# A change to a kernel

A Trainium2 kernel in raw Bass. Each change is traced through the code before it is run; then its result is given, and at the end why.

## The inputs

From the reference program:

~~~python
kernel_name = 'mk_gnn_preln_d4_gnn_r8_5c631a'
~~~

The reference program's inputs, by name, type and shape:

~~~text
x: float32 [12500, 64]
src: int32 [200000]
dst: int32 [200000]
edge_attr_64: float32 [200000, 64]
edge_weight: float32 [200000]
edge_weight_n2: float32 [200000]
L0_gnn_msg_W1: float32 [192, 64]
L0_gnn_msg_b1: float32 [64]
L0_gnn_msg_W2: float32 [64, 64]
L0_gnn_msg_b2: float32 [64]
L0_gnn_upd_W1: float32 [128, 64]
L0_gnn_upd_b1: float32 [64]
L0_gnn_upd_W2: float32 [64, 64]
L0_gnn_upd_b2: float32 [64]
L1_gnn_W: float32 [64, 64]
L1_gnn_b: float32 [64]
L1_gnn_deg_coeff: float32 [2]
L1_gnn_coeff_param: float32 [3]
L1_gnn_scale_param: float32 [1]
L2_gnn_W1_l: float32 [64, 64]
L2_gnn_b1_l: float32 [64]
L2_gnn_W1_r: float32 [64, 64]
L2_gnn_W2_l: float32 [64, 64]
L2_gnn_b2_l: float32 [64]
L2_gnn_W2_r: float32 [64, 64]
L3_gnn_attn_w: float32 [128, 1]
L3_gnn_lin_w: float32 [64, 128]
L3_gnn_lin_b: float32 [64]
~~~

## The kernel

This version passes the check below. Parts that the changes do not touch are left out, as marked.

~~~python
from contextlib import ExitStack
import concourse.bass as bass
from concourse import mybir
P = 128
D = 64
TPC = 8
CE = P * TPC
U = 8
LEAD = 4
HOTS = 4
KEPT = (2, 6)
KRING = 6
EARLY = (2, 3)
GT = 10
XG = 42
NEG = -1.0e30
BIG = 1.0e30
TOP = 96
SB = 256
TG = 30
# ... lines 21 to 23 left out
JP = TG // 2
# ... lines 25 to 33 left out
        self.sem, self.before = sem, 0
    def at(self, g):
        return self.before + g + 1
def gnn_kernel(nc, a, out):
    N, E = a["x"].shape[0], a["src"].shape[0]
    def loop(eng, start, end):
        return nc.Fori(start, end, engines=bass.OrderedEngineSet([eng.engine]), hint_back_edge=True)
    C = -(-E // CE)
    NG = -(-(N + P) // (2 * P * GT)) * 2
    NT = NG * GT
    NPAD = NT * P
# ... lines 45 to 49 left out
    NGR = -(-E // GE)
    NSB = -(-N // SB)
    TWICE_G = NGR * GE - E
    assert NGR % 2 and NSB % 2 and NSB // 2 == 24 and E >= GE
    with ExitStack() as ctx:
        def sb(name, shape, dt=F32):
            return ctx.enter_context(nc.sbuf_tensor(name, shape, dt))
        def sem(name):
            return ctx.enter_context(nc.semaphore(name))
# ... lines 59 to 73 left out
        soft = dram("soft", (NPAD, D + 2))
        kept_chunks = [c for c in range(C - 1) if c % U in KEPT]
        kept_rows = dram("kept_rows", (len(kept_chunks), P, TPC * D))
        soft_dst = dram("soft_dst", (NPAD, 1))
        X = sb("X", [P, NT, D])
        acc = sb("acc", [P, NPAD])
# ... lines 80 to 82 left out
        base_i = sb("base_i", [1, C], I32)
        rounds_i = sb("rounds_i", [1, 1], I32)
        ident = sb("ident", [P, P])
# ... lines 86 to 88 left out
        small = sb("small", [P, 32])
# ... lines 90 to 93 left out
        cmax = sb("cmax", [P, NSB])
        rounds2_i = sb("rounds2_i", [1, 1], I32)
        rounds3_i = sb("rounds3_i", [1, 1], I32)
        rebuild3_i = sb("rebuild3_i", [1, 1], I32)
        rebuild_i = sb("rebuild_i", [1, 1], I32)
        upper = sb("upper", [P, P], BF16)
        select = sb("select", [P, 2 * TG], BF16)
        before_j = sb("before_j", [TG, TG], BF16)
        ones30 = sb("ones30", [TG, P], BF16)
# ... lines 103 to 108 stand in the diff
        w_msg2 = sb("w_msg2", [D + 1, D])
        w_msg2T = sb("w_msg2T", [D, D + 1])
        w_fold = sb("w_fold", [D + 1, D + 1])
        w_upd2 = sb("w_upd2", [D + 1, D])
        w_att = sb("w_att", [D + 1, D])
        w_r1 = sb("w_r1", [D + 1, D])
        w_l1 = sb("w_l1", [D, D])
        w_r2 = sb("w_r2", [D + 1, D])
# ... lines 117 to 122 left out
        ps = ctx.enter_context(nc.psum_tensor("ps", [P, 8, 512], F32))
# ... lines 124 to 127 left out
        def hold(eng):
            eng.sem_inc(s_held, 1)
        def bc(v, shape):
            return v.broadcast_to(shape)
# ... lines 132 to 138 left out
        def by_edge(v, lo, n):
            return v[lo:lo + n * CE].rearrange("(c p j) -> p c j", p=P, j=TPC)
        s_z = sem("zeroed")
        with nc.Block() as block:
            W1, U1 = a["L0_gnn_msg_W1"], a["L0_gnn_upd_W1"]
            loads += [
                (X[:, 0:FULL, :], a["x"][0:FULL * P].rearrange("(t p) d -> p t d", p=P)),
                (X[0:TAIL, FULL, :], a["x"][FULL * P:N]),
# ... lines 147 to 168 left out
            def _(sp):
                sp.wait_ge(s_z, 4)
# ... lines 171 to 174 left out
            def _(act):
                act.wait_ge(s_z, 4)
                with nc.allow_non_contiguous_dma("columns of small weights"):
# ... lines 178 to 182 left out
            def _(pool):
                pool.memset(ident[:], 0.0).then_inc(s_i, 1)
                pool.memset(lower[:], 1.0).then_inc(s_i, 1)
                pool.iota(iota_f[:], [[1, P]], base=0, channel_multiplier=0, allow_small_or_imprecise_dtypes=True).then_inc(s_i, 1)
                pool.iota(trash[:], [[1, 1]], base=N, channel_multiplier=1, allow_small_or_imprecise_dtypes=True).then_inc(s_i, 1)
                pool.wait_ge(s_i, 4)
                pool.affine_select(out=ident[:], in_=ident[:], compare_op=ALU.not_equal, fill=1.0, base=0,
# ... lines 190 to 206 left out
            def _(dve):
                dve.memset(X[:, FULL:NT, :], 0.0).then_inc(s_z, 1)
                dve.memset(w_in[D:D + 1, 0:D], 0.0).then_inc(s_z, 1)
                dve.memset(w_own[D:D + 1, D:D + 2], 0.0).then_inc(s_z, 1)
                dve.memset(w_edge[:], 0.0).then_inc(s_z, 1)
                dve.memset(w_hm[:], 0.0).then_inc(s_z, 1)
                dve.memset(w_fold[:, D:D + 1], 0.0).then_inc(s_z, 1)
                dve.wait_ge(s_z, 6)
                dve.memset(w_hm[D:D + 1, D:D + 1], 1.0).then_inc(s_z, 1)
                dve.memset(w_fold[D:D + 1, D:D + 1], 1.0).then_inc(s_z, 1)
# ... lines 217 to 227 stand in the diff
        outs = [0, 0]
        keepN = keep[:].rearrange("p (t d) -> p t d", d=D)
        psT = ps[0:D, 0:3, :].rearrange("p b q -> p (b q)")
        SPAN, PB = 66, 7
        parts = [(b, PB * b, min(PB, GT - PB * b)) for b in range(-(-GT // PB))]
        FIRST, SECOND = 3, 5
        def tiles_of(b, n, lo, hi):
            return ps[:, b, 0:n * SPAN].rearrange("p (t m) -> p t m", m=SPAN)[:, :, lo:hi]
        def each(v, n=GT):
            return v.rearrange("p (t o) -> p t o", o=1).broadcast_to([P, n, D])
# ... lines 238 to 250 left out
        def phase(name, take, plan, rows, early=None, counting=None):
            with ExitStack() as scratch:
                used = []
                def pair(n, shape):
                    return [scratch.enter_context(nc.sbuf_tensor(f"{name}_{n}{k}", shape, F32)) for k in range(2)]
# ... lines 256 to 258 left out
                zN, zT, rN = (pair("zN", [P, GT, D]), pair("zT", [D + 1, GT * P]), pair("rN", [P, GT, D + 1])) if take == "msg" else (None,) * 3
                tN = pair("tN", [P, GT, D]) if take in (None, "sage1", "sage2", "soft") else None
                tS = pair("tS", [P, GT, 1])
                rest = rN if take == "msg" else xc
# ... lines 263 to 278 left out
                def store(k):
                    table, buf, cols, step, _ = rows[k]
                    def f(sp, g, s, turn):
                        after(sp, step, g)
                        hold(sp)
                        with nc.allow_non_contiguous_dma("a column of scores"):
                            sp.dma_start(node_rows(table, g), group_of(T, g)[:, :, 0:cols] if buf == "T" else src_of[buf][s][:, :, 0:cols]).then_inc(out_sem[k][s], 16)
# ... lines 286 to 530 left out
                if take in ("prop", "sage1", "sage2"):
                    @block.gpsimd
                    def _(pool):
                        for g in range(NG):
                            nodes = slice(g * (GT * P), (g + 1) * (GT * P))
                            if take != "prop":
                                after(pool, "sums", g)
                            done(pool.memset(acc[0:TOP, nodes], 0.0), "zeroed")
                            if take == "sage2":
                                done(pool.memset(acc[TOP:TOP + 1, nodes], NEG), "no_max")
            for k in range(len(rows)):
# ... lines 542 to 546 left out
        gathered = [sem(f"gathered{k}") for k in range(U)]
# ... lines 548 to 551 left out
        def zero_records():
            half = REC0 + 3300
            with nc.Block() as block:
                @block.vector
                def _(dve):
                    dve.memset(acc[:, REC0:half], 0.0).then_inc(s_acc0, 1)
                @block.gpsimd
                def _(pool):
                    pool.memset(acc[:, half:REC1], 0.0).then_inc(s_acc0, 1)
                    pool.memset(acc[:, DST0:DST1], 0.0).then_inc(s_acc0, 1)
        def move_bases(dve, to_start):
            if to_start:
                dve.tensor_copy(base_bc[:], base0[:]).then_inc(s_next, 1)
            else:
                dve.tensor_scalar(base_bc[:], base_bc[:], float(P), float(N), ALU.add, ALU.min).then_inc(s_next, 1)
            dve.drain()
# ... lines 568 to 574 stand in the diff
                kept_in = {h: scope.enter_context(nc.semaphore(f"{name}_kept{h}")) for h in kept}
                def buf(n, shape, dt=F32, k=2):
                    return [scope.enter_context(nc.sbuf_tensor(f"{name}_{n}{i}", shape, dt)) for i in range(k)]
# ... lines 578 to 584 stand in the diff
                    B[n] = buf(n, shape, dt, k)
                load_inc = 16 * ((win_table is not None) + edges)
                with nc.Block() as block:
                    @block.vector
                    def _(dve):
                        if "msg" in B:
                            for m in B["msg"]:
                                dve.memset(m[:, :, D:D + 1], 1.0).then_inc(s_const, 1)
                            n_const[0] += len(B["msg"])
                            dve.wait_ge(s_const, n_const[0])
                        move_bases(dve, True)
                rounds = nc.values_load(rounds_i[0:1, 0:1], min_val=1, max_val=NT)
                with nc.Fori(0, rounds) as r:
                    def at(c, back=0):
                        return c + (1 + U - back)
                    def chunks(eng, *stages):
                        def iteration(i, k, hi):
                            for lag, body in stages:
                                s = k - lag
                                if s < hi and not (isinstance(i, int) and i * U + s < 0):
                                    body((i * U) + s, s % U, i + (s // U + 1), isinstance(i, int) and i * U + s == C - 1)
                        for k in range(U):
                            iteration(0, k, U)
                        with loop(eng, 1, C // U) as i:
                            for k in range(U):
                                iteration(i, k, U)
                        for k in range(C % U + max(lag for lag, _ in stages)):
                            iteration(C // U, k, C % U)
                    def wait_gather(eng, h, turn):
                        if h in kept:
# ... lines 615 to 617 left out
                    def wait_loads(eng, h, turn):
                        eng.wait_ge(loaded[h % 2], turn * (U // 2 * load_inc) + (h // 2 + 1 - U // 2) * load_inc)
                    K = dict(S=S, B=B, at=at, rows_user=rows_user, oh_user=oh_user, wait_gather=wait_gather, wait_loads=wait_loads, chunks=chunks)
                    def run(eng, key):
                        chunks(eng, *[(lag, lambda c, h, turn, last, f=f: f(K, eng, c, h, turn)) for lag, f in programs[key]])
                    def gather(eng, c, h, turn):
                        if h in kept:
                            return
                        eng.wait_ge(S[rows_user], at(c, U))
                        eng.wait_ge(S["idx"], at(c))
                        hold(eng)
                        for j in range(TPC):
                            if j and j % 2 == 0:
                                user, back = paces[j // 2 - 1]
                                if not (isinstance(c, int) and at(c, back) <= 0):
                                    eng.wait_ge(S[user], at(c, back))
                                    hold(eng)
                            gather_tile(eng, h, j)
                    def gather_tile(eng, h, j):
                        eng.indirect_dma_start(B["G"][h][:, j, :], None, src_table, bass.IndirectOffsetOnAxis(
                            ap=B["idx"][h][:, j:j + 1], axis=0)).then_inc(gathered[h], 16)
                    with nc.Block() as block:
                        if load_inc:
                            @block.sync
                            def _(sp):
                                def body(c, h, turn, last):
                                    b = h % 2
                                    if win_table is not None:
                                        first = sp.value_load(base_i[0:1, bass.ds(c, 1)], min_val=0, max_val=N)
# ... lines 647 to 653 stand in the diff
                                        lo = E - CE if last else c * CE
                                        rows = a["edge_attr_64"][bass.ds(lo, CE), :].rearrange("(p j) d -> p j d", j=TPC)
                                        sp.dma_start(B["edge"][b][:], rows).then_inc(loaded[b], 16)
                                def load_kept(c, h, turn, last):
                                    if h in kept:
                                        sp.wait_ge(S[rows_user], at(c, U))
                                        hold(sp)
                                        q = (turn + -1) * len(kept) + kept.index(h)
                                        sp.dma_start(B["G"][h][:].rearrange("p j d -> p (j d)"), kept_rows[bass.ds(q, 1)].rearrange("o p n -> p (o n)")).then_inc(kept_in[h], 16)
# ... lines 663 to 667 left out
                        def _(dve):
                            for s in S.values():
                                dve.sem_inc(s, U)
                            run(dve, "dve")
                            dve.wait_ge(S[last_stage], at(C - 1))
# ... lines 673 to 679 left out
                    with nc.Block() as block:
                        @block.gpsimd
                        def _(eng):
                            landed = [(k not in kept) * (C // U + (k < C % U)) * (16 * TPC) for k in range(U)]
# ... lines 684 to 688 left out
                        def _(sp):
                            for s in [*S.values(), *loaded, *kept_in.values(), s_held]:
# ... lines 691 to 693 left out
        def wide(v, m):
            return v.rearrange("p (j o) -> p j o", o=1).broadcast_to([P, TPC, m])
        iota_all = iota_f[:].rearrange("p (o n) -> p o n", o=1).broadcast_to([P, TPC, P])
        banks = lambda b: ps[:, b:b + 2, :].rearrange("p b q -> p (b q)").rearrange("p (j n) -> p j n", n=P)
        def one_hot(K, dve, c, h, turn):
            S, B, at, b = K["S"], K["B"], K["at"], h % 2
            dve.tensor_scalar(B["drel"][b][:], cols_of(dstf, c), base_bc[:, bass.ds(c, 1)], None, ALU.subtract).then_inc(S["drel"], 1)
            dve.wait_ge(S[K["oh_user"]], at(c, HOTS))
            dve.wait_ge(S["drel"], at(c))
            dve.tensor_tensor(B["OH"][h % HOTS][:], iota_all, wide(B["drel"][b][:], P), ALU.is_equal).then_inc(S["oh"], 1)
        def copy_indices(K, act, c, h, turn):
            S, B, at = K["S"], K["B"], K["at"]
            act.wait_ge(S[K["rows_user"]], at(c, U))
            hold(act)
            act.activation(B["idx"][h][:], cols_of(srci, c), ACT.Copy).then_inc(S["idx"], 1)
        def turn_one_hot(K, pe, c, h, turn):
            S, B, at, b = K["S"], K["B"], K["at"], h % 2
            pe.wait_ge(S["oh"], at(c))
            pe.wait_ge(S["oht"], at(c, 1))
            for j in range(TPC):
                ins = pe.transpose(banks(0)[:, j, :], B["OH"][h % HOTS][:, j, :], ident[:])
            ins.then_inc(S["oh_turned"], 1)
        def take_one_hot(K, act, c, h, turn, user):
            S, B, at, b = K["S"], K["B"], K["at"], h % 2
            act.wait_ge(S["oh_turned"], at(c))
            act.wait_ge(S[user], at(c, 2))
            act.activation(B["OHT"][b][:], banks(0), ACT.Copy).then_inc(S["oht"], 1)
        def sum_by_node(K, pe, rows, m, c, h):
            S, B, at = K["S"], K["B"], K["at"]
            pe.wait_ge(S["acc"], at(c, 2))
            for j in range(TPC):
                ins = pe.matmul(ps[0:m, 6 + h % 2, 0:P], rows(j), B["OH"][h % HOTS][:, j, :], start=(j == 0), stop=(j == TPC - 1))
            ins.then_inc(S["sums"], 1)
        def add_sums(K, dve, m, c, h):
            S, at = K["S"], K["at"]
            first = dve.value_load(base_i[0:1, bass.ds(c, 1)], min_val=0, max_val=N)
            dve.wait_ge(S["sums"], at(c))
            dve.wait_ge(S["acc"], at(c, 1))
            w = acc[0:m, bass.ds(first, P)]
            dve.tensor_tensor(w, w, ps[0:m, 6 + h % 2, 0:P], ALU.add).then_inc(S["acc"], 1)
        def msg_dve_split(K, dve, c, h, turn):
# ... lines 735 to 738 left out
            dve.tensor_copy(hi, B["win"][b][:]).then_inc(S["wp_hi"], 1)
            dve.wait_ge(S["wp_hi"], at(c))
            dve.tensor_tensor(B["wrest"][b][:], B["win"][b][:], hi, ALU.subtract).then_inc(S["wp_rest"], 1)
# ... lines 742 to 744 left out
            dve.tensor_tensor(lo, B["wrest"][b][:], mid, ALU.subtract).then_inc(S["wp_lo"], 1)
        def msg_dve(K, dve, c, h, turn):
            S, B, at, b = K["S"], K["B"], K["at"], h % 2
            dve.wait_ge(S["pre"], at(c))
            dve.wait_ge(S["sums"], at(c, 2))
            K["wait_gather"](dve, h, turn)
            dve.tensor_tensor(B["msg"][b][:, :, 0:D], ps[:, 4 + b, :].rearrange("p (j d) -> p j d", d=D), B["G"][h][:], ALU.add).then_inc(S["summed"], 1)
        def msg_dve_add(K, dve, c, h, turn):
            add_sums(K, dve, D + 1, c, h)
        def msg_act_prep(K, act, c, h, turn):
# ... lines 755 to 757 left out
            act.activation(B["edgeT"][b][:], banks(2)[:, 0:TPC // 2, :], ACT.Copy).then_inc(S["edgeT"], 1)
        def msg_act(K, act, c, h, turn):
            S, B, at, b = K["S"], K["B"], K["at"], h % 2
            act.wait_ge(S["summed"], at(c))
            act.activation(B["msg"][b][:, :, 0:D], B["msg"][b][:, :, 0:D], ACT.Relu).then_inc(S["msg"], 1)
# ... lines 763 to 771 left out
        def msg_pe(K, pe, c, h, turn):
            S, B, at, b = K["S"], K["B"], K["at"], h % 2
            pe.wait_ge(S["edgeT"], at(c))
            pe.wait_ge(S["oht"], at(c))
# ... lines 776 to 784 left out
        def msg_pe_sum(K, pe, c, h, turn):
            S, B, at, b = K["S"], K["B"], K["at"], h % 2
            pe.wait_ge(S["msg"], at(c))
# ... lines 788 to 811 left out
        def group_setup():
            with ExitStack() as scope:
                def buf(n, shape, dt=F32):
                    return scope.enter_context(nc.sbuf_tensor("g_" + n, shape, dt))
                src_i, dst_i, ew, ew2, dst = g_src_i, g_dst_i, g_ew, g_ew2, g_dst
                src, blk, part, soft_p = (buf(n, [P, NGR, TG]) for n in ("src", "blk", "part", "softplus"))
# ... lines 818 to 820 left out
                with nc.Block() as block:
# ... lines 822 to 829 left out
                    def _(dve):
# ... lines 831 to 833 left out
                        dve.scalar_tensor_tensor(soft_p[:], ew2, -1.0, ew2, ALU.mult, ALU.min).then_inc(plus, 1)
# ... lines 835 to 837 left out
                        dve.tensor_scalar(part[:], src[:], 1.0 / SB, 0.5 / SB - 0.5, ALU.mult, ALU.add).then_inc(made, 1)
                        dve.wait_ge(made, 3)
                        dve.tensor_scalar(blk[:], part[:], ROUND, ROUND, ALU.add, ALU.subtract).then_inc(made, 1)
# ... lines 841 to 844 left out
                        dve.tensor_scalar(recs[:, :, 1, :], part[:], 1.0, None, ALU.add).then_inc(made, 1)
# ... lines 846 to 854 left out
                        dve.tensor_tensor(ew, ew, part[:], ALU.mult).then_inc(weighed, 1)
# ... lines 856 to 862 left out
                        dve.tensor_tensor(recs[:, :, 4, :], ew, recs[:, :, 3, :], ALU.subtract).then_inc(weighed, 1)
# ... lines 864 to 882 left out
                    def _(act):
                        act.wait_ge(plus, 1)
                        act.activation(soft_p[:], soft_p[:], ACT.Exp).then_inc(plus, 1)
                        act.wait_ge(plus, 2)
                        act.activation(soft_p[:], soft_p[:], ACT.Ln, bias=small[:, 1:2]).then_inc(plus, 1)
# ... lines 888 to 905 left out
        def clear_beside(pool):
            for lo, hi in ((0, REC0), (REC1 + TPC * D, KEPT0), (KEPT0 + 3 * TPC * D, DST0), (DST1 + 2 * TPC * D, NPAD)):
                pool.memset(acc[:, lo:hi], 0.0).then_inc(s_acc0, 1)
        def finish_kept(pool):
# ... lines 910 to 914 left out
            pool.memset(acc[:, REC1:REC1 + TPC * D], 0.0).then_inc(s_acc0, 1)
            pool.memset(acc[:, DST1:DST1 + 2 * TPC * D], 0.0).then_inc(s_acc0, 1)
            pool.memset(acc[:, KEPT0:KEPT0 + 3 * TPC * D], 0.0).then_inc(s_acc0, 1)
            pool.inc_swdge_sem(gathered[0:KRING], [n * (16 * TPC) for n in count], mode="sub")
        def build_slots(name, groups, depth, final):
            with ExitStack() as scope:
# ... lines 921 to 923 left out
                loaded = [scope.enter_context(nc.semaphore(f"{name}_loaded{k}")) for k in range(depth)]
                left = [scope.enter_context(nc.semaphore(f"{name}_left{k}")) for k in range(depth)]
                def buf(n, shape, dt=F32, k=depth):
                    return [scope.enter_context(nc.sbuf_tensor(f"{name}_{n}{i}", shape, dt)) for i in range(k)]
# ... lines 928 to 932 left out
                oh, carry, totS = buf("oh", [P, JP, NSB, 2], BF16), buf("carry", [TG, JP, NSB, 2], BF16), buf("totS", [TG, NSB, 2], BF16)
# ... lines 934 to 936 left out
                cols, ids, rows = buf("cols", [P, 2, NSB]), buf("ids", [P, 2 * NSB], BF16), buf("rows", [2 * NSB, P], BF16)
# ... lines 938 to 941 left out
                def at(g, back=0):
                    return g + (1 + depth - back)
# ... lines 944 to 961 left out
                def sp_body(sp, g, b, turn):
                    sp.wait_ge(S["fields"], at(g, depth))
                    hold(sp)
                    sp.dma_start(recb[b][:].rearrange("p k j -> p (k j)"), rec_b[bass.ds(g, 1)].rearrange("o p n -> p (o n)")).then_inc(loaded[b], 16)
                    sp.dma_start(recf[b][:], rec_f[bass.ds(g, 1)].rearrange("o p n -> p (o n)")).then_inc(loaded[b], 16)
                def sp_store(sp, g, b, turn):
                    sp.wait_ge(S["rows"], at(g))
                    sp.wait_ge(S["base"], at(g))
                    hold(sp)
                    sp.dma_start(srow[bass.ds(g, 1)].rearrange("o (s n) -> (o s) n", n=P), rows[b][0:NSB, :]).then_inc(left[b], 16)
                    sp.dma_start(pair_rows[:, 0, bass.ds(g * P, P)], rows[b][0:NSB, :]).then_inc(left[b], 16)
                    sp.dma_start(pair_rows[:, 1, bass.ds(g * P, P)], rows[b][NSB:2 * NSB, :]).then_inc(left[b], 16)
                    sp.dma_start(dcol[bass.ds(g, 1)].rearrange("o p n -> p (o n)"), cols[b][:, 0, :]).then_inc(left[b], 16)
                    sp.dma_start(bcol[:, bass.ds(g * NSB, NSB)], cols[b][:, 1, :]).then_inc(left[b], 16)
                def dve_body(dve, g, b, turn):
# ... lines 977 to 981 left out
                    else:
                        field, target = lambda k: recb[b][:, k, :], recf[b][:]
                        dve.wait_ge(loaded[b], (turn + 1) * 32)
                    dve.tensor_tensor(oh[b][:], iota_s[:], over_s(field(0), NSB), ALU.is_equal).then_inc(S["oh"], 1)
                    dve.tensor_scalar(dlo[b][:], target, gbase[:, bass.ds(g, 1)], -1.0, ALU.subtract, ALU.subtract).then_inc(S["dlo"], 1)
                    dve.tensor_scalar(t[b][:, 0, :], target, gbase[:, bass.ds(g, 1)], SB / 2 - 0.5, ALU.subtract, ALU.subtract).then_inc(S["off"], 1)
                    dve.wait_ge(S["routed"], at(g, depth))
                    dve.wait_ge(S["oh"], at(g))
# ... lines 990 to 993 left out
                    dve.tensor_tensor(carry[b][:], over_j(totS[b][:]), over_s(before_j[:], NSB), ALU.mult).then_inc(S["carry"], 1)
# ... lines 995 to 998 left out
                    dve.tensor_tensor(t[b][:, 1, :], t[b][:, 0, :], t[b][:, 0, :], ALU.mult).then_inc(S["inside"], 1)
                    dve.wait_ge(S["cnt"], at(g))
                    dve.tensor_tensor(flat(prod[b][:]).rearrange("p (k n) -> p k n", n=NB), ps[:, 1:4, 0:NB], flat(oh[b][:]).rearrange("p (k n) -> p k n", n=NB),
                                      ALU.mult).then_inc(S["prod"], 1)
                    dve.tensor_tensor(cmax[:], cmax[:], ps[:, 7, 256:256 + NSB], ALU.max).then_inc(S["most"], 1)
# ... lines 1004 to 1006 left out
                    dve.tensor_scalar(t[b][:, 3, :], t[b][:, 2, :], gstate[:, 2:3], -1.0, ALU.subtract, ALU.subtract).then_inc(S["late"], 1)
# ... lines 1008 to 1176 left out
        STEPS, BATCH, RING = NSB // 2 + 1, 5, 5
# ... lines 1178 to 1181 left out
        def att_slots():
            with ExitStack() as scope:
# ... lines 1184 to 1194 left out
                with nc.Fori(0, rounds) as r:
                    with ExitStack() as inner:
                        def buf(n, shape, dt=F32, k=2):
                            return [inner.enter_context(nc.sbuf_tensor(f"att_{n}{i}", shape, dt)) for i in range(k)]
                        near = acc[:, 0:WIN // 2].bitcast(BF16).rearrange("p (g h k d) -> p g h k d", g=NGR, h=2, k=3)
                        left = acc[:, WIN // 2:NPAD]
                        RW = 2 * PC * P
                        rows = [left[:, k * (RW // 2):(k + 1) * (RW // 2)].bitcast(BF16).rearrange("p (f n) -> p f n", f=2) for k in range(2)]
# ... lines 1203 to 1210 left out
                        def sp_load(sp, i, s):
# ... lines 1212 to 1215 left out
                            if isinstance(i, int) and i == 0 and s < QS:
                                for g in range(q * PC, q * PC + m):
                                    first = sp.value_load(gbase_i[0:1, g:g + 1], min_val=0, max_val=N)
# ... lines 1219 to 1257 left out
                        def dve_v(dve, i, s):
# ... lines 1259 to 1262 left out
                            dve.tensor_tensor(V[s % 4][:, 0:m, :], C_[s % 4][:, 0:m, 0:D], w, ALU.mult).then_inc(S["v"], 1)
                        def dve_rest(dve, i, s):
# ... lines 1265 to 1267 left out
                            dve.tensor_tensor(v, v, Vp[s % 4][:, 0:m, 0:D], ALU.subtract).then_inc(S["rest"], 1)
                        def dve_lo(dve, i, s):
                            b, q, n, m = place(i, s)
                            dve.wait_ge(S["mid"], n + 1)
                            dve.tensor_tensor(Vp[s % 4][:, 0:m, 2 * D:3 * D], V[s % 4][:, 0:m, :], Vp[s % 4][:, 0:m, D:2 * D], ALU.subtract).then_inc(S["lo"], 1)
# ... lines 1273 to 1284 left out
                        def dve_dot(dve, i, s):
# ... lines 1286 to 1290 left out
                            dve.tensor_tensor(prod[:, 0:m, :], ps[:, s % 2, 0:m * W65].rearrange("p (c d) -> p c d", d=W65), C_[s % 4][:, 0:m, :], ALU.mult).then_inc(S["prod"], 1)
# ... lines 1292 to 1295 left out
                        def dve_weight(dve, i, s):
# ... lines 1297 to 1305 left out
                            dve.tensor_tensor(t[:, 3, 0:w], t[:, 1, 0:w], t[:, 2, 0:w], ALU.mult).then_inc(S["sim"], 1)
                            dve.wait_ge(S["sim"], p + 1)
                            dve.scalar_tensor_tensor(t[:, 4, 0:w], t[:, 3, 0:w], 0.0, mine[:, 0, :], ALU.max, ALU.mult).then_inc(S["pos"], 1)
                            dve.scalar_tensor_tensor(t[:, 5, 0:w], t[:, 3, 0:w], 0.0, mine[:, 1, :], ALU.min, ALU.mult).then_inc(S["neg"], 1)
# ... lines 1310 to 1391 left out
        def slot_sums(name):
            with ExitStack() as scope:
# ... lines 1394 to 1408 left out
                with nc.Fori(0, rounds) as r:
                    with ExitStack() as inner:
                        def buf(n, shape, dt=F32, k=2):
                            return [inner.enter_context(nc.sbuf_tensor(f"{name}_{n}{i}", shape, dt)) for i in range(k)]
                        rows, ohT = buf("rows", [P, 2 * BATCH * P], BF16, RING), buf("ohT", [P, 2, 2 * BATCH * P], BF16)
# ... lines 1414 to 1416 left out
                        G, red = buf("G", [P, 2, 3 * D], BF16, RING), buf("red", [P, 2, D])
# ... lines 1418 to 1420 left out
                        def sp_load(sp, i, s):
# ... lines 1422 to 1426 left out
                            if q % BATCH == 0:
# ... lines 1428 to 1430 left out
                                sp.dma_start(rows[ring][:, 0:w], srow[bass.ds(g, 1), 2 * q * P:2 * q * P + w].broadcast_to([P, w])).then_inc(rows_in[ring], 16)
# ... lines 1432 to 1454 left out
                        def dve_add(dve, i, s):
# ... lines 1456 to 1458 left out
                            first = dve.value_load(gbase_i[0:1, bass.ds(g, 1)], min_val=0, max_val=N)
# ... lines 1460 to 1470 left out
                        def dve_chunk(dve, i, s):
# ... lines 1472 to 1475 left out
                            dve.tensor_scalar(chunk_off[k][:], chunk_dst[:, bass.ds(n, 1), :].rearrange("p o j -> p (o j)"), base_bc[:, bass.ds(n + (C - XG), 1)], None, ALU.subtract).then_inc(S["coff"], 1)
# ... lines 1477 to 1480 left out
                        def dve_chunk_add(dve, i, s):
# ... lines 1482 to 1484 left out
                            first = dve.value_load(base_i[0:1, bass.ds(n + (C - XG), 1)], min_val=0, max_val=N)
# ... lines 1486 to 1504 left out
                        def act_take(act, i, s):
# ... lines 1506 to 1508 left out
                            act.activation(G[s % RING][:, 0:m, :], ps[:, s % RING, 0:m * 3 * D].rearrange("p (c n) -> p c n", c=m), ACT.Copy).then_inc(S["taken"], 1)
# ... lines 1510 to 1532 left out
                        def pe_turn(pe, i, s):
# ... lines 1534 to 1539 left out
                            hold(pe)
                            for half in range(2):
                                ins = pe.transpose(ps[0:D, 7, half * P:(half + 1) * P], red[s // STEPS][:, half, :], ident[:])
                            ins.then_inc(S["turned"], 1)
                        with nc.Block() as block:
                            @block.sync
                            def _(sp):
                                with nc.allow_non_contiguous_dma("rows for every partition"):
# ... lines 1548 to 1571 left out
                                for s in [*S.values(), *rows_in, *cols_in, s_held]:
                                    sp.sem_clear(s)
                    build_slots(name + "_next", rebuild, 1, False)
        def soft_act_prep(K, act, c, h, turn):
            S, B, at, b = K["S"], K["B"], K["at"], h % 2
            act.wait_ge(S["oh_turned"], at(c))
            act.wait_ge(S["top"], at(c, 2))
            act.activation(B["pen"][b][:], banks(0), ACT.Identity, bias=small[:, 8:9], scale=BIG)
            act.wait_ge(S["spread"], at(c, 2))
# ... lines 1581 to 1647 stand in the diff
            sp2 = ps[:, 4, 0:2 * TPC].rearrange("p (j k) -> p k j", k=2)
            K["wait_gather"](dve, h, turn)
            dve.wait_ge(S["spread"], at(c))
            dve.tensor_tensor(e[:, 0], G[:, :, D + 1], sp2[:, 0], ALU.add).then_inc(S["e1"], 1)
            dve.wait_ge(S["e1"], at(c))
            dve.scalar_tensor_tensor(e[:, 1], e[:, 0], 0.01, e[:, 0], ALU.mult, ALU.max).then_inc(S["e2"], 1)
            dve.wait_ge(S["e2"], at(c))
            dve.tensor_tensor(e[:, 2], e[:, 1], sp2[:, 1], ALU.subtract).then_inc(S["e3"], 1)
            dve.wait_ge(S["e3"], at(c))
            dve.tensor_scalar(e[:, 3], e[:, 2], 0.0, None, ALU.min).then_inc(S["e4"], 1)
        def soft_dve_msg(K, dve, c, h, turn):
            S, B, at, b = K["S"], K["B"], K["at"], h % 2
            dve.wait_ge(S["ex"], at(c))
            dve.wait_ge(S["sums"], at(c, 2))
            dve.tensor_tensor(B["msg"][b][:], B["G"][h][:, :, 0:D + 1], wide(B["e"][b][:, 4], D + 1), ALU.mult).then_inc(S["msg"], 1)
        def soft_dve_add(K, dve, c, h, turn):
            S, B, at, b = K["S"], K["B"], K["at"], h % 2
# ... lines 1665 to 1681 stand in the diff
                sp.dma_start(dst, src).then_inc(ld_index, 16)
        counts = ExitStack()
        count_s = counts.enter_context(nc.sbuf_tensor("count_s", [P, JP, NSB, 2], BF16))
        count_slot = counts.enter_context(nc.sbuf_tensor("count_slot", [P, JP, P, 2], BF16))
        s_counted = sem("counted")
        def count_tiles(pool):
            pool.iota(count_s[:], [[0, JP], [1, NSB], [0, 2]], base=0, channel_multiplier=0, allow_small_or_imprecise_dtypes=True).then_inc(s_counted, 1)
            pool.iota(count_slot[:], [[0, JP], [1, P], [0, 2]], base=1, channel_multiplier=0, allow_small_or_imprecise_dtypes=True).then_inc(s_counted, 1)
# ... lines 1690 to 1694 left out
        work = acc[:, 4 * C * TPC:]
# ... lines 1696 to 1700 left out
        with nc.Block() as block:
# ... lines 1702 to 1716 left out
            def _(dve):
# ... lines 1718 to 1724 left out
                dve.scalar_tensor_tensor(coef[:, 7:8], coef[:, 6:7], -1.0, coef[:, 6:7], ALU.mult, ALU.min).then_inc(c_v, 1)
                dve.tensor_reduce(coef[:, 8:9], coef[:, 2:5], AX, ALU.max).then_inc(c_v, 1)
                dve.wait_ge(c_v, 6)
                dve.tensor_scalar(coef[:, 2:5], coef[:, 2:5], coef[:, 8:9], None, ALU.subtract).then_inc(c_v, 1)
# ... lines 1729 to 1734 left out
                dve.tensor_scalar(coef[:, 10:13], coef[:, 10:13], coef[:, 9:10], coef[:, 6:7], ALU.mult, ALU.mult).then_inc(c_v, 1)
# ... lines 1736 to 1750 left out
                dve.tensor_tensor(hi_bc, hi_bc, base_bc[:], ALU.subtract).then_inc(c_v, 1)
                dve.tensor_copy(base0[:], base_bc[:])
                dve.tensor_copy(base_i[:], base_bc[0:1, :]).then_inc(c_v, 1)
                dve.wait_ge(c_v, 26)
                dve.tensor_reduce(small[:, 6:7], hi_bc, AX, ALU.max).then_inc(c_v, 1)
                dve.tensor_scalar(lim, iota_f[:, 0:NT], float(P), None, ALU.mult).then_inc(c_v, 1)
                dve.wait_ge(c_v, 28)
                dve.tensor_scalar(lim, lim, small[:, 6:7], None, ALU.is_le).then_inc(c_v, 1)
                dve.wait_ge(c_v, 29)
                dve.tensor_reduce(small[:, 7:8], lim, AX, ALU.add).then_inc(c_v, 1)
                dve.wait_ge(c_v, 30)
                dve.tensor_copy(rounds_i[:], small[0:1, 7:8]).then_inc(c_v, 1)
                dve.wait_ge(c_v, 31)
            @block.scalar
            def _(act):
                act.wait_ge(c_v, 7)
                act.activation(coef[:, 10:13], coef[:, 2:5], ACT.Exp).then_inc(c_a, 1)
                act.activation(coef[:, 7:8], coef[:, 7:8], ACT.Exp).then_inc(c_a, 1)
                act.wait_ge(c_a, 2)
                act.activation(coef[:, 7:8], coef[:, 7:8], ACT.Ln, bias=small[:, 1:2]).then_inc(c_a, 1)
            @block.tensor
            def _(pe):
# ... lines 1773 to 1777 left out
                pe.transpose(ps[0:D, 6, 0:D], w_lin[:, D:2 * D], ident[0:D, 0:D]).then_inc(c_p, 1)
# ... lines 1779 to 1787 left out
        edge_pass("msg", "drel oh idx oh_turned oht edge_turned edgeT wp_hi wp_rest wp_mid wp_lo pre summed msg sums acc", msg_src, D,
# ... lines 1789 to 1792 left out
                  rows_user="summed", win_user="wp_rest", win_table=msg_dst, wcols=D, edges=True, oht=BF16, kept=KEPT,
                  paces=(("sums", U), ("oh_turned", U - 3), ("pre", U - 2)))
# ... lines 1795 to 1797 left out
        phase("after_msg", "msg", {"v": [(4, "rest"), (2, "xc"), (1, "z"), (2, "var"), (2, "h"), (3, "wh"), (1, "x_msg"), (3, "norm2"), (4, "lo")],
                                   "a": [(2, "square"), (2, "std"), (0, "sums"), (2, "hT"), (1, "zT"), (4, "mid"), (3, "wh_square"), (3, "norm"), (3, "hi")],
# ... lines 1800 to 1806 left out
        first_edge = XG * GE - (C - XG) * CE
        whole, part = first_edge // CE, first_edge % CE // TPC
        assert XG % 2 == 0 and 0 <= first_edge and whole < XG and part % 32 == 0
        s_chunks, s_masked = sem("chunk_columns"), sem("chunks_masked")
        with nc.Block() as block:
# ... lines 1812 to 1817 left out
            def _(dve):
                dve.tensor_copy(chunk_iota[:], iota_f[:].rearrange("p (o n t) -> p o n t", o=1, t=1).broadcast_to([P, TPC // 2, P, 2])).then_inc(s_masked, 1)
# ... lines 1820 to 1822 left out
                if part:
                    dve.memset(chunk_dst[0:part, whole, :], -4.0 * P).then_inc(s_masked, 1)
# ... lines 1825 to 1829 left out
        phase("after_sage1", "sage1", {"v": [(1, "mean"), (2, "rest"), (2, "own"), (2, "lo")], "a": [(0, "sums"), (1, "hi"), (2, "mid"), (1, "hT")],
# ... lines 1831 to 1837 left out
        again = sem("edge_columns_again")
        with nc.Block() as block:
            @block.sync
            def _(sp):
                sp.dma_start(dstf[:].rearrange("p c j -> p (c j)"), dst_kept[:]).then_inc(again, 16)
                sp.dma_start(srci[:].rearrange("p c j -> p (c j)"), src_kept[:]).then_inc(again, 16)
                sp.wait_ge(again, 32)
        phase("after_sage2", "sage2", {"v": [(1, "mean"), (2, "xc"), (2, "var"), (3, "scores"), (2, "h")],
# ... lines 1846 to 1860 stand in the diff
        with nc.Block() as block:
            @block.sync
            def _(sp):
                sp.dma_start(out[0:FULL * P].rearrange("(t p) d -> p t d", p=P), X[:, 0:FULL, :]).then_inc(s_out, 16)
                sp.dma_start(out[FULL * P:N], X[0:TAIL, FULL, :]).then_inc(s_out, 16)
                sp.wait_ge(s_out, 32)
def kernel(**inputs):
    import numpy as _np
# ... lines 1869 to 1881 left out
~~~

## The check

Each version is built for the chip and then run in the instruction-level simulator with its race detector on. The run must end, and the outputs must be finite and agree with the reference within bounds. A version can fail by a data race, a semaphore race, a deadlock, NaN or inf, wrong values, a read of memory that it has not written, or a refusal by the build. The simulator fills memory that was never written with NaN and refuses most reads of bytes that still belong to an earlier tile. The race detector takes semaphore waits and drains, with what follows from them, as order. Queue order serves between TensorE's matmuls and transposes, except in the row-tile case below; on another engine it does not order a compute instruction's write after an earlier compute instruction's read, whatever the distance. It also counts as data races, when nothing orders them, two engines on one PSUM bank and 32-partition quadrant, reads included; two matmuls from different row tiles of one tiling mode into one bank and quadrant; and two Pool instructions in which different Q7 cores both read or both write the same 16 partitions, the cores being counted from each operand's start partition. A wait on an engine's compute instruction covers its earlier compute instructions. Most reads of SBUF or PSUM bytes last written under another tensor's name are refused, padding included.

## Change 1, to the kernel above

~~~diff
--- before.py
+++ after.py
@@ -103,6 +103,7 @@
         ident_b = sb("ident_b", [P, P], BF16)
         iota256 = sb("iota256", [P, SB], BF16)
         iota_p1 = sb("iota_p1", [P, 2])
+        ones65 = sb("ones65", [1, D + 1])
         w_in = sb("w_in", [D + 1, 3 * D])
         w_edge = sb("w_edge", [2 * D, 2 * D])
         w_upd1 = sb("w_upd1", [D, D])
@@ -217,11 +218,12 @@
                 dve.memset(small[:, 0:1], 1.0e-5).then_inc(s_z, 1)
                 dve.memset(small[:, 1:2], 1.0).then_inc(s_z, 1)
                 dve.memset(small[:, 8:9], -BIG).then_inc(s_z, 1)
+                dve.memset(ones65[:], 1.0).then_inc(s_z, 1)
                 dve.wait_ge(s_i, 6)
                 dve.tensor_copy(ident_b[:], ident[:]).then_inc(s_z, 1)
                 dve.memset(gstate[:], 0.0).then_inc(s_z, 1)
                 dve.memset(cmax[:], 0.0).then_inc(s_z, 1)
-                dve.wait_ge(s_z, 14)
+                dve.wait_ge(s_z, 15)
         steps = {}
         s_ones = sem("ones_row")
         out_sem = [[sem(f"rows_out{k}_{s}") for s in range(2)] for k in range(2)]
@@ -568,7 +570,7 @@
             dve.tensor_copy(base_i[:], base_bc[0:1, :]).then_inc(s_next, 1)
             dve.drain()
         def edge_pass(name, stages, src_table, cols, bufs, programs, rows_user, oh_user="sums", win_user="pre",
-                      last_stage="acc", win_table=None, wcols=0, edges=False, oht=F32, kept=(), paces=()):
+                      last_stage="acc", win_table=None, wcols=0, wroom=0, edges=False, oht=F32, kept=(), paces=()):
             with ExitStack() as scope:
                 S = {n: scope.enter_context(nc.semaphore(f"{name}_{n}")) for n in stages.split()}
                 loaded = [scope.enter_context(nc.semaphore(f"{name}_loaded{k}")) for k in range(2)]
@@ -578,7 +580,7 @@
                 B = {"G": buf("G", [P, TPC, cols], k=U), "idx": buf("idx", [P, TPC], I32, k=U),
                      "OH": buf("OH", [P, TPC, P], k=HOTS), "drel": buf("drel", [P, TPC])}
                 if win_table is not None:
-                    B["win"], B["OHT"] = buf("win", [P, wcols]), buf("OHT", [P, TPC, P], oht)
+                    B["win"], B["OHT"] = buf("win", [P, wcols + wroom]), buf("OHT", [P, TPC, P], oht)
                 if edges:
                     B["edge"] = buf("edge", [P, TPC, D])
                 for n, shape, dt, k in bufs:
@@ -647,7 +649,7 @@
                                         sp.wait_ge(S[win_user], at(c, 2))
                                         hold(sp)
                                         with nc.allow_non_contiguous_dma("a window's column"):
-                                            sp.dma_start(B["win"][b][:], win_table[bass.ds(first, P), 0:wcols]).then_inc(loaded[b], 16)
+                                            sp.dma_start(B["win"][b][:, 0:wcols], win_table[bass.ds(first, P), 0:wcols]).then_inc(loaded[b], 16)
                                     if edges:
                                         sp.wait_ge(S["edge_turned"], at(c, 2))
                                         hold(sp)
@@ -1581,67 +1583,68 @@
             act.activation(B["OHT"][b][:], banks(0), ACT.Copy).then_inc(S["oht"], 1)
         def soft_act_ratio(K, act, c, h, turn):
             S, B, at, b = K["S"], K["B"], K["at"], h % 2
-            act.wait_ge(S["em"], at(c))
-            act.activation(B["Q"][b][:, 0:TOP], B["q"][b][:, 7:8].broadcast_to([P, TOP]), ACT.Exp).then_inc(S["ratio"], 1)
+            act.wait_ge(S["less"], at(c))
+            act.activation(B["ab"][b][:], B["ab"][b][:], ACT.Exp).then_inc(S["ratio"], 1)
         def soft_act_ex(K, act, c, h, turn):
             S, B, at, b = K["S"], K["B"], K["at"], h % 2
             act.wait_ge(S["e4"], at(c))
             act.activation(B["e"][b][:, 4], B["e"][b][:, 3], ACT.Exp).then_inc(S["ex"], 1)
         def soft_pe_spread(K, pe, c, h, turn):
             S, B, at, b = K["S"], K["B"], K["at"], h % 2
-            pe.wait_ge(S["em"], at(c))
+            pe.wait_ge(S["peak"], at(c))
             pe.wait_ge(S["oht"], at(c))
             pe.wait_ge(S["e3"], at(c, 1))
             for j in range(TPC):
-                ins = pe.matmul(ps[:, 4, 2 * j:2 * j + 2], B["OHT"][b][:, j, :], B["em"][b][:], start=True, stop=True)
+                ins = pe.matmul(ps[:, 4, 2 * j:2 * j + 2], B["OHT"][b][:, j, :], B["win"][b][:], start=True, stop=True)
             ins.then_inc(S["spread"], 1)
+        def soft_pe_peaks(K, pe, c, h, turn):
+            S, B, at, b = K["S"], K["B"], K["at"], h % 2
+            pe.wait_ge(S["peak"], at(c))
+            pe.wait_ge(S["top_row"], at(c, 1))
+            pe.matmul(ps[0:TOP + 1, 5, b * P:(b + 1) * P], B["win"][b][:, 1:2].broadcast_to([P, TOP + 1]), ident[:], start=True, stop=True).then_inc(S["peaks"], 1)
         def soft_pe_scores(K, pe, c, h, turn):
             S, B, at, b = K["S"], K["B"], K["at"], h % 2
             K["wait_gather"](pe, h, turn)
             pe.wait_ge(S["top"], at(c, 1))
             for j in range(TPC):
-                pe.transpose(banks(2)[:, j, :], B["G"][h][:, j, D + 1:D + 2].broadcast_to([P, P]), ident[:])
-            pe.wait_ge(S["mrow"], at(c))
-            pe.wait_ge(S["top_row"], at(c, 1))
-            pe.matmul(ps[:, 5, 2 * P:2 * P + 1], B["mrow"][b][:], small[0:1, 1:2], start=True, stop=True).then_inc(S["old"], 1)
-        def soft_pe_rows(K, pe, c, h, turn):
+                ins = pe.transpose(banks(2)[:, j, :], B["G"][h][:, j, D + 1:D + 2].broadcast_to([P, P]), ident[:])
+            ins.then_inc(S["scores"], 1)
+        def ratios(b):
+            return ps[0:D + 1, 6 + b, P:3 * P]
+        def soft_pe_ratio(K, pe, c, h, turn):
             S, B, at, b = K["S"], K["B"], K["at"], h % 2
             pe.wait_ge(S["ratio"], at(c))
-            pe.wait_ge(S["scaled"], at(c, 2))
-            pe.matmul(ps[0:TOP + 1, 5, b * P:(b + 1) * P], B["Q"][b][:], ident[:], start=True, stop=True).then_inc(S["rows"], 1)
+            pe.wait_ge(S["acc"], at(c, 2))
+            pe.matmul(ratios(b), ones65[:], B["ab"][b][:], start=True, stop=True).then_inc(S["rows"], 1)
         def soft_pe_sum(K, pe, c, h, turn):
             pe.wait_ge(K["S"]["msg"], K["at"](c))
             sum_by_node(K, pe, lambda j: K["B"]["msg"][h % 2][:, j, :], D + 1, c, h)
-        def soft_dve_old(K, dve, c, h, turn):
-            S, B, at, b = K["S"], K["B"], K["at"], h % 2
-            first = dve.value_load(base_i[0:1, bass.ds(c, 1)], min_val=0, max_val=N)
-            dve.wait_ge(S["top_row"], at(c, 1))
-            dve.wait_ge(S["old"], at(c, 2))
-            hold(dve)
-            dve.tensor_copy(B["mrow"][b][:], acc[TOP:TOP + 1, bass.ds(first, P)]).then_inc(S["mrow"], 1)
         def soft_dve_top(K, dve, c, h, turn):
             S, B, at, b = K["S"], K["B"], K["at"], h % 2
-            q, em, t_dst = B["q"][b], B["em"][b], B["win"][b]
-            dve.wait_ge(S["old"], at(c))
+            q, win = B["q"][b], B["win"][b]
+            dve.wait_ge(S["scores"], at(c))
             dve.wait_ge(S["oht"], at(c))
             hold(dve)
             dve.tensor_tensor_reduce(B["junk"][0][:], two_banks(2), B["pen"][b].rearrange("p j n -> p (j n)"), 1.0, NEG, ALU.add, ALU.max,
-                                     q[:, 2:3]).then_inc(S["top"], 1)
-            dve.tensor_copy(q[:, 0:1], ps[:, 5, 2 * P:2 * P + 1])
+                                     q[:, 0:1]).then_inc(S["top"], 1)
+            K["wait_loads"](dve, h, turn)
             dve.wait_ge(S["top"], at(c))
-            dve.tensor_tensor(q[:, 1:2], ps[:, 5, 2 * P:2 * P + 1], q[:, 2:3], ALU.max).then_inc(S["new"], 1)
-            K["wait_loads"](dve, h, turn)
-            dve.wait_ge(S["new"], at(c))
+            dve.tensor_tensor(q[:, 1:2], q[:, 0:1], win[:, 0:1], ALU.add).then_inc(S["u"], 1)
+            dve.wait_ge(S["u"], at(c))
+            dve.scalar_tensor_tensor(win[:, 1:2], q[:, 1:2], 0.01, q[:, 1:2], ALU.mult, ALU.max).then_inc(S["peak"], 1)
+        def soft_dve_row(K, dve, c, h, turn):
+            S, B, at, b = K["S"], K["B"], K["at"], h % 2
+            first = dve.value_load(base_i[0:1, bass.ds(c, 1)], min_val=0, max_val=N)
+            best, peaks = acc[TOP:TOP + 1, bass.ds(first, P)], ps[TOP:TOP + 1, 5, b * P:(b + 1) * P]
+            dve.wait_ge(S["peaks"], at(c))
+            dve.wait_ge(S["top_row"], at(c, 1))
+            hold(dve)
+            dve.tensor_tensor(B["apart"][b][:], best, peaks, ALU.subtract).then_inc(S["apart"], 1)
+            dve.tensor_tensor(best, best, peaks, ALU.max).then_inc(S["top_row"], 1)
+            dve.wait_ge(S["apart"], at(c))
             dve.wait_ge(S["rows"], at(c, 2))
-            dve.tensor_copy(B["Q"][b][:, TOP:TOP + 1], q[:, 1:2])
-            dve.tensor_scalar(q[:, 3:5], q[:, 0:2], t_dst[:, 0:1], None, ALU.add).then_inc(S["u"], 1)
-            dve.wait_ge(S["u"], at(c))
-            dve.scalar_tensor_tensor(q[:, 5:7], q[:, 3:5], 0.01, q[:, 3:5], ALU.mult, ALU.max).then_inc(S["l"], 1)
-            dve.wait_ge(S["l"], at(c))
-            dve.wait_ge(S["spread"], at(c, 2))
-            dve.tensor_tensor(q[:, 7:8], q[:, 5:6], q[:, 6:7], ALU.subtract)
-            dve.tensor_copy(em[:, 0:1], t_dst[:, 0:1])
-            dve.tensor_copy(em[:, 1:2], q[:, 6:7]).then_inc(S["em"], 1)
+            dve.tensor_scalar(B["ab"][b][0:1, 0:P], B["apart"][b][:], 0.0, None, ALU.min)
+            dve.tensor_scalar(B["ab"][b][0:1, P:2 * P], B["apart"][b][:], -1.0, 0.0, ALU.mult, ALU.min).then_inc(S["less"], 1)
         def soft_dve_score(K, dve, c, h, turn):
             S, B, at, b = K["S"], K["B"], K["at"], h % 2
             e, G = B["e"][b], B["G"][h]
@@ -1665,17 +1668,13 @@
             first = dve.value_load(base_i[0:1, bass.ds(c, 1)], min_val=0, max_val=N)
             w = acc[0:D + 1, bass.ds(first, P)]
             dve.wait_ge(S["rows"], at(c))
+            dve.wait_ge(S["sums"], at(c))
             dve.wait_ge(S["acc"], at(c, 1))
-            dve.tensor_tensor(w, w, ps[0:D + 1, 5, b * P:(b + 1) * P], ALU.mult).then_inc(S["scaled"], 1)
-            dve.wait_ge(S["sums"], at(c))
+            dve.tensor_tensor(w, w, ratios(b)[:, 0:P], ALU.mult).then_inc(S["scaled"], 1)
+            dve.tensor_tensor(B["part"][b][:], ps[0:D + 1, 6 + b, 0:P], ratios(b)[:, P:2 * P], ALU.mult).then_inc(S["part"], 1)
             dve.wait_ge(S["scaled"], at(c))
-            dve.tensor_tensor(w, w, ps[0:D + 1, 6 + b, 0:P], ALU.add).then_inc(S["acc"], 1)
-        def soft_dve_row(K, dve, c, h, turn):
-            S, B, at, b = K["S"], K["B"], K["at"], h % 2
-            first = dve.value_load(base_i[0:1, bass.ds(c, 1)], min_val=0, max_val=N)
-            dve.wait_ge(S["rows"], at(c))
-            hold(dve)
-            dve.tensor_copy(acc[TOP:TOP + 1, bass.ds(first, P)], ps[TOP:TOP + 1, 5, b * P:(b + 1) * P]).then_inc(S["top_row"], 1)
+            dve.wait_ge(S["part"], at(c))
+            dve.tensor_tensor(w, w, B["part"][b][:], ALU.add).then_inc(S["acc"], 1)
         two_banks = lambda b: ps[:, b:b + 2, :].rearrange("p b q -> p (b q)")
         def load_indices(sp):
             for dst, src in index_loads:
@@ -1846,15 +1845,14 @@
                                        "a": [(0, "sums"), (2, "square"), (2, "std"), (2, "hT")],
                                        "p": [(1, "mean"), (3, "own"), (2, "turned")]},
               [(soft, "hN", D + 2, "row", 3), (soft_dst, "tS", 1, "row", 3)])
-        edge_pass("soft", "drel oh idx oh_turned oht mrow old top new u l em ratio spread rows e1 e2 e3 e4 ex msg scaled top_row sums acc",
+        edge_pass("soft", "drel oh idx oh_turned oht scores top u peak peaks apart top_row less ratio rows spread e1 e2 e3 e4 ex msg scaled part sums acc",
                   soft, D + 2,
-                  [("msg", [P, TPC, D + 1], F32, 2), ("q", [P, 8], F32, 2), ("e", [P, 5, TPC], F32, 2), ("em", [P, 2], F32, 2),
-                   ("mrow", [1, P], F32, 2), ("Q", [P, TOP + 1], F32, 2), ("pen", [P, TPC, P], F32, 2), ("junk", [P, CE], F32, 1)],
-                  {"dve": [(LEAD + 1, soft_dve_old), (LEAD, one_hot), (LEAD + 2, soft_dve_score), (LEAD + 1, soft_dve_top), (LEAD + 2, soft_dve_msg),
-                           (LEAD + 3, soft_dve_add), (LEAD + 1, soft_dve_row)],
-                   "act": [(0, copy_indices), (LEAD + 2, soft_act_ex), (LEAD, soft_act_prep), (LEAD + 1, soft_act_ratio)],
-                   "pe": [(LEAD + 2, soft_pe_spread), (LEAD + 1, soft_pe_scores), (LEAD, turn_one_hot), (LEAD + 3, soft_pe_sum), (LEAD + 1, soft_pe_rows)]},
-                  rows_user="msg", win_user="em", win_table=soft_dst, wcols=1, paces=(("spread", U - 2), ("oh_turned", U - 4), ("sums", U - 1)))
+                  [("msg", [P, TPC, D + 1], F32, 2), ("q", [P, 2], F32, 2), ("e", [P, 5, TPC], F32, 2), ("apart", [1, P], F32, 2),
+                   ("ab", [1, 2 * P], F32, 2), ("part", [D + 1, P], F32, 2), ("pen", [P, TPC, P], F32, 2), ("junk", [P, CE], F32, 1)],
+                  {"dve": [(LEAD, one_hot), (LEAD + 2, soft_dve_score), (LEAD + 1, soft_dve_top), (LEAD + 2, soft_dve_row), (LEAD + 2, soft_dve_msg), (LEAD + 3, soft_dve_add)],
+                   "act": [(0, copy_indices), (LEAD + 2, soft_act_ex), (LEAD, soft_act_prep), (LEAD + 2, soft_act_ratio)],
+                   "pe": [(LEAD + 2, soft_pe_spread), (LEAD + 2, soft_pe_peaks), (LEAD + 1, soft_pe_scores), (LEAD, turn_one_hot), (LEAD + 3, soft_pe_ratio), (LEAD + 3, soft_pe_sum)]},
+                  rows_user="msg", win_user="peaks", win_table=soft_dst, wcols=1, wroom=1, paces=(("spread", U - 2), ("oh_turned", U - 4), ("sums", U - 1)))
         edge_cols.close()
         phase("leave", "soft", {"v": [(1, "soft")], "a": [(0, "sums")], "p": [(1, "mean")]}, [])
         s_out = sem("out")
~~~

### Trace

1. Hunks in order.
- A `ones65` row `[1, 65]` is added.
- Its memset is added, and the last `s_z` wait goes from 14 to 15.
- `edge_pass` gets `wroom`. `win` becomes `[P, wcols + wroom]`, and the window DMA writes only `[:, 0:wcols]`.
- The soft stages are rewritten. `soft_pe_peaks` uses bank 5 and `soft_pe_ratio` uses columns P:3P of banks 6 and 7. `soft_dve_row` holds the running maximum in `acc[TOP]`, and `soft_act_ratio` works on `ab`.
- `soft_dve_add` now scales the old sum and the chunk's sum, through `part`.
- The stage list, buffers, lags and `win_user="peaks"` change.

2. `ones65`. One more `then_inc(s_z, 1)` goes with one more in the final wait. The early `dve.wait_ge(s_z, 6)` stands before the new line. The row is written in the first block, long before the soft pass, so its bytes and the count are sound.

3. `win`. In the soft pass it is `[P, 2]`: column 0 comes from the DMA and column 1 from the DVE. `soft_pe_spread(c)` reads both after `peak(c)`, and `peak(c)` follows `wait_loads`. Could the DMA for c overwrite the window while spread(c-2) reads it? It waits for `peaks` at(c, 2), and the peaks matmul for c-2 stands behind spread(c-2) on PE. The wait covers it. For the DVE's write of column 1, top(c) waits `scores(c)`. PE issues spread(c-1) and peaks(c-1) before scores(c), so the older readers are finished. For msg, `wroom=0` leaves the slice whole.

4. Values. For a node without an edge in the chunk, top is about -1e30 and peak is max(-1e28, -1e30) = -1e28. In the first chunk best = -1e30, so apart is about -9.9e29. The factors are exp(-9.9e29) = 0 on a zero sum and exp(0) = 1 on a zero chunk. For a node with a finite best, apart = 1e28, and the factors are 1 and 0. With a first real peak after -1e28, the factors are 0 and 1. The spread peak is that of the chunk, and the second factor rescales it to the new maximum. The arithmetic stays finite and is the online softmax.

5. Bank 5. PE writes peaks(c) after `top_row(c-1)`, and that increment covers the earlier apart instruction, so both DVE readers of bank 5 are done. The DVE reads after `peaks(c)`. No collision is possible there.

6. Banks 6 and 7. For c = 10, `ratios(0)` is bank 6, columns 128:384, and the sums use columns 0:128. Both wait for `acc` at(c, 2), the end of chunk 8. The start flag of the sum matmul clears bits, not data, and the ratio matmul was a single complete group, so its numbers survive. The DVE waits for both `rows` and `sums` before reading bank 6. This is ordered.

7. Deadlock? At trip k PE runs spread(k-6), peaks(k-6), scores(k-5), turn(k-4), ratio(k-7), sum(k-7). DVE runs one_hot(k-4), score(k-6), top(k-5), row(k-6), msg(k-6), add(k-7). Spread(k-6) needs peak(k-6), made in trip k-1. Row(k-6) needs peaks(k-6), which stands before scores(k-5), and rows(k-8), finished a trip earlier. ACT's ratio(k-6) follows prep(k-4), which needs turn(k-4), top(k-6) and spread(k-6). PE's ratio(k-7) uses ACT work of the previous trip. First trips pass through the U offset. No cycle appears.

8. `ab` and `apart`. `ab[b]` is rewritten after `rows(c-2)`, so PE has read it. ACT reads after `less(c)`, whose increment on the second writer covers the first. `apart[b]` is rewritten two chunks later, after `top_row(c-1)`. Were the two reads of `apart` from c-2 finished? The row stage of c-1 is followed by `add(c-2)`, which waits `rows(c-2)`; that follows ratio(c-2) and `less(c-2)`. Closed.

9. `best` in `soft_dve_row`. The first instruction, `tensor_tensor(B["apart"][b][:], best, peaks, ALU.subtract)`, reads `acc[96, first:first+128]`. The very next, `tensor_tensor(best, best, peaks, ALU.max)`, writes the same bytes. Does anything order that write after the read? `wait_ge(S["apart"], at(c))` stands after the max, not before it. The waits before the subtract concern peaks(c) and top_row(c-1), neither of which follows the subtract. `hold(dve)` is a semaphore increment by the sequencer, standing before both, and no drain lies between. The check states that queue order on an engine other than TensorE does not order a write after an earlier read, whatever the distance. For c = 0 the subtract reads and the max writes the same row with nothing between, and so for every chunk.

10. Is the pair perhaps one that kept code also has? In the coefficient block, `tensor_reduce` reads `coef[:, 2:5]` and `dve.wait_ge(c_v, 6)` comes before the subtract that overwrites it, so there the order is explicit. The removed `soft_dve_old` read the row and `soft_dve_row` wrote it only after `rows`, which followed mrow, PE and the rest. That chain is gone.

11. Other places. In `soft_dve_add`, `w` is scaled, `part` is built from PSUM, and both are waited for before the add. `part[b]` is rewritten after `acc(c-1)`. Operands: the DVE takes one PSUM input in each of subtract, max and scale. The `part` product takes two PSUM inputs: `ps[0:D + 1, 6 + b, 0:P]` and `ratios(b)[:, P:2 * P]`. The Trainium skill's PSUM page says a VectorE instruction may take at most one tensor input from PSUM, the second being read as zeros. That is a second fault: either the build refuses it, or chunk sums become zero.

12. Weighing. Two faults stand: the unordered write of `best` after its read, and two PSUM tensor inputs in one DVE instruction. The skill describes the latter as running on the chip with zeros and no error, which does not show a refusal by the builder; a refusal would come first if there is one. The unordered pair comes at the first soft chunk's row stage, ahead of that chunk's `part` product. The forecast is a data race, with a build refusal as the main alternative.

Verdict before the run: it fails with a data race (chance of passing: 4 in 100).

### Result

The version was refused by the build.

~~~text
AssertionError: tensor_tensor: in0 and in1 cannot both be in PSUM; an instruction reads at most one non-scalar input from PSUM (copy one to SBUF first)
  line 609, in chunks: iteration(0, k, U)
  line 607, in iteration: body((i * U) + s, s % U, i + (s // U + 1), isinstance(i, int) and i * U + s == C - 1)
  line 624, in <lambda>: chunks(eng, *[(lag, lambda c, h, turn, last, f=f: f(K, eng, c, h, turn)) for lag, f in programs[key]])
  line 1674, in soft_dve_add: dve.tensor_tensor(B["part"][b][:], ps[0:D + 1, 6 + b, 0:P], ratios(b)[:, P:2 * P], ALU.mult).then_inc(S["part"], 1)
~~~

## Trying a fix

Step 11 found it: line 1674's in0 `ps[0:D + 1, 6 + b, 0:P]` and in1 `ratios(b)[:, P:2 * P]` both lie in PSUM. One must pass through SBUF; `part` serves. Step 9's unordered write of `best` remains behind the refusal; the `apart` wait is put earlier to order it.

~~~diff
--- before.py
+++ after.py
@@ -1641,6 +1641,6 @@
             hold(dve)
             dve.tensor_tensor(B["apart"][b][:], best, peaks, ALU.subtract).then_inc(S["apart"], 1)
+            dve.wait_ge(S["apart"], at(c))
             dve.tensor_tensor(best, best, peaks, ALU.max).then_inc(S["top_row"], 1)
-            dve.wait_ge(S["apart"], at(c))
             dve.wait_ge(S["rows"], at(c, 2))
             dve.tensor_scalar(B["ab"][b][0:1, 0:P], B["apart"][b][:], 0.0, None, ALU.min)
@@ -1671,7 +1671,8 @@
             dve.wait_ge(S["sums"], at(c))
             dve.wait_ge(S["acc"], at(c, 1))
+            dve.tensor_copy(B["part"][b][:], ratios(b)[:, P:2 * P])
             dve.tensor_tensor(w, w, ratios(b)[:, 0:P], ALU.mult).then_inc(S["scaled"], 1)
-            dve.tensor_tensor(B["part"][b][:], ps[0:D + 1, 6 + b, 0:P], ratios(b)[:, P:2 * P], ALU.mult).then_inc(S["part"], 1)
             dve.wait_ge(S["scaled"], at(c))
+            dve.tensor_tensor(B["part"][b][:], ps[0:D + 1, 6 + b, 0:P], B["part"][b][:], ALU.mult).then_inc(S["part"], 1)
             dve.wait_ge(S["part"], at(c))
             dve.tensor_tensor(w, w, B["part"][b][:], ALU.add).then_inc(S["acc"], 1)
~~~

The copy puts the second factor in `part`; the wait for `scaled` covers that earlier copy, so the product reads finished bytes and takes one PSUM input. `acc(c-1)` protects the older readers of `part`. The maximum now follows the subtract. Counts and buffers stay the same, and no wait is added across engines. The main remaining risk is a fault in the new matmuls or a left-out line, hidden until now by the refusal. Chance of passing: 83 in 100.

The patched version passed the check.

The run confirms that a copy into `part` clears the refusal; the patched version was not run on a chip. The copy cures the fault and keeps the two-factor update. The moved `apart` wait has no part in clearing the refusal. The pass does not show whether the check needs the moved wait.

## Why change 1 failed

The deciding rule comes from the message, and the Trainium skill's PSUM page states the same limit: a VectorE instruction takes at most one tensor input from PSUM. Before the change, `soft_dve_add` kept to it. Its product paired `w`, in `acc`, with a slice of bank 5, and its sum paired `w` with a slice of bank `6 + b`. The builder asserts while the instructions are emitted, so no race check is run.

On a chip. The build refuses this version, so no program exists and nothing reaches a chip.

The trace in hindsight. Step 11 found the fault, but step 12 ranked it second, arguing from the skill's account of silicon that a refusal was unproven. The check builds every version before it is simulated, so an operand that the build refuses precedes any race.

Step 9's race is neither confirmed nor refuted by the refusal or by the patched version's pass. The refusal comes before any race check, and the patched version orders the pair. By the rule printed with the check, queue order on the DVE does not order the maximum's write of `best` after the subtract's read. What fails is the forecast in step 12, which put a data race before the build's refusal.

In step 8, the order of the row stage of c-1 and add(c-2) agrees with the lags.

To carry over. When a change gives a VectorE instruction two tensor inputs, resolve each, helper functions included, to its memory: at most one may be in PSUM, and this build refuses a `tensor_tensor` with two, ahead of any race check. A pointer scalar does not count.
